# A change to a kernel

A Trainium2 kernel in raw Bass. Each change is traced through the code before it is run; then its result is given, and at the end why.

## The inputs

From the reference program:

~~~python
kernel_name = 'mk_hybrid_d1_jaxref_r8_64d692'
~~~

The reference program's inputs, by name, type and shape:

~~~text
L0_attn_a_x: float32 [16, 256, 128]
L0_attn_a_wq: float32 [128, 128]
L0_attn_a_bq: float32 [128]
L0_attn_a_wk: float32 [128, 128]
L0_attn_a_bk: float32 [128]
L0_attn_a_wv: float32 [128, 128]
L0_attn_a_bv: float32 [128]
L0_attn_a_wo: float32 [128, 128]
L0_attn_a_bo: float32 [128]
L0_attn_b_W_qkv: float32 [128, 384]
L0_attn_b_b_qkv: float32 [384]
L0_attn_b_W_proj: float32 [128, 128]
L0_attn_b_b_proj: float32 [128]
L0_ffn_Wr: float32 [128, 8]
L0_ffn_Wg: float32 [8, 128, 512]
L0_ffn_Wu: float32 [8, 128, 512]
L0_ffn_Wd: float32 [8, 512, 128]
~~~

## The kernel

This version passes the check below. Parts that the changes do not touch are left out, as marked.

~~~python
import struct
from contextlib import ExitStack
import concourse.bass as bass
from concourse import mybir
F32 = mybir.dt.float32
BF16 = mybir.dt.bfloat16
I32 = mybir.dt.int32
ALU = mybir.AluOpType
ACT = mybir.ActivationFunctionType
AX_X = mybir.AxisListType.X
P = 128
B, T, D = 16, 256, 128
H, HD = 16, 8
NBLK = B * T // P
TERMS = 6
ROWS = TERMS * HD
E, HID = 8, 512
HB = HID // P
G = 2
GBLK = NBLK // G
NT = 2 * GBLK + E - 1
CST_DESC, CST_TILE, CST_HEAD, CST_TRIU = 0, E, E + NT, E + NT + P
CST_COLS = CST_TRIU + P
TILES = G * NT
EPS = 1e-5
NEG = -3.0e38
MINUS_ONES = struct.unpack("<f", bytes([0x80, 0xBF, 0x80, 0xBF]))[0]
DEPTH_SCALE = float(12.0 ** -0.5)
PCH = 23
POS = [8 * (h // 8) + 4 * (h % 2) + (h % 8) // 2 for h in range(H)]
RING = 3
RSQRT_MAGIC = float(0x5F3759DF)
def after(eng, sem, value):
    if isinstance(value, int) and value <= 0:
        return
    eng.wait_ge(sem, value)
class Layer:
    pass
def build(nc, A, out):
    with ExitStack() as ctx:
        def sb(name, shape, dt=F32):
            return ctx.enter_context(nc.sbuf_tensor(name, shape, dt))
        def psum(name):
            return ctx.enter_context(nc.psum_tensor(name, [P, 512], F32))
        def sem(name):
            return ctx.enter_context(nc.semaphore(name))
        def dram(name, shape, dt=F32):
            return nc.dram_tensor(name, shape, dt, kind="Internal").ap()
# ... lines 49 to 76 left out
        on = sb("on", [P, D])
# ... lines 78 to 87 left out
        wg = sb("wg", [P, E * HID])
# ... lines 89 to 116 left out
        wgc = [sb(f"wgc{i}", [P, HID]) for i in range(2)]
# ... lines 118 to 142 left out
        r_sem = {n: sem("R_" + n) for n in ["xn", "T_ps", "T", "lg_ps", "lg", "d12", "e12", "pickb", "cnt_ps", "cnt",
                                            "slots", "x"]}
        r_scat = [sem(f"R_scat{g}") for g in range(G)]
        r_gat = [[sem(f"R_gat{g}{q}") for q in range(4)] for g in range(G)]
        f_sem = {n: sem("F_" + n) for n in ["T_ps", "xT", "wg", "wu", "g", "u", "silu", "h", "y_ps", "y"]}
# ... lines 148 to 150 left out
        def link(ins):
            chain[0] += 1
            ins.then_inc(s_chain, 1)
            nc.vector.wait_ge(s_chain, chain[0])
        SEMS = ["w", "w_vo", "wp", "bcol_ps", "bcol", "xs", "xT_ps", "xT", "qk_ps", "qk", "split", "scr_w", "stack",
# ... lines 156 to 158 left out
        def layer(tag, causal):
            L = Layer()
            L.tag, L.causal = tag, causal
            L.s = {n: sem(f"{tag}_{n}") for n in SEMS}
            L.w_in = sb(f"w_in{tag}", [P, 4, D])
            L.w_perm = sb(f"w_perm{tag}", [P, 2, D])
            L.b_in = sb(f"b_in{tag}", [1, 2, D])
            L.b_wide = sb(f"b_wide{tag}", [P, 2, D])
            L.b_perm = sb(f"b_perm{tag}", [1, 2, D])
            L.b_col = sb(f"b_col{tag}", [P, 2])
            L.pe_hook = L.act_hook = L.dve_hook = L.pool_hook = L.sp_hook = None
            return L
        LA = layer("A", True)
        LB = layer("B", False)
        LB.s["pT"] = LB.s["exp"]
        def kcols(L):
            return 384 if L.causal else 512
        def pe_setup(pe, L):
            s = L.s
            pe.wait_ge(s["wp"], 4)
            pe.wait_ge(s_const_dve, 2)
            for o in range(2):
                last = nc.tensor.matmul(psM[:, o:o + 1], L.b_perm[0:1, o, :], ones_row[0:1, 0:1],
                                        start=(o == 0), stop=True, skip_group_check=True)
            last.then_inc(s["bcol_ps"], 1)
# ... lines 184 to 196 left out
        def pe_qk(pe, L, j):
            s = L.s
            after(pe, s["xT"], j + 1)
            for o in range(2):
                last = nc.tensor.matmul(psM[:, o * T:(o + 1) * T], L.w_perm[:, o, :], xT[j % 3][:],
                                        start=(o == 0), stop=True, skip_group_check=True)
            last.then_inc(s["qk_ps"], 1)
        def pe_qsum(pe, L, j):
            s = L.s
            after(pe, s["col"], 4 * j + 2)
            after(pe, s["v"], j - 1)
            after(pe, s["bc"], 2 * (j - 1))
            nc.tensor.matmul(psM[:, 0:T], head_ones, absq[:],
                             start=True, stop=True, skip_group_check=True).then_inc(s["qsum_ps"], 1)
        def pe_rows(pe, L, j):
            s = L.s
            after(pe, s["col"], 4 * j + 4)
            after(pe, s["qsum"], j + 1)
            for i in range(4):
                last = nc.tensor.transpose(psM[0:1, i * P:(i + 1) * P], st[:, i:i + 1], ident[:])
            last.then_inc(s["row_ps"], 1)
# ... lines 218 to 240 left out
            def out_transposes(qb):
                for q in range(4):
                    last = nc.tensor.transpose(psN[:, q * P:(q + 1) * P], oT[:, q, qb * P:(qb + 1) * P], ident[:])
                last.then_inc(s["tO_ps"], 1)
            def out_transpose_on(qb):
                after(pe, s["on"], 2 * bO + qb + 1)
                nc.tensor.transpose(psN[:, 0:P], on[:], ident[:]).then_inc(s["onT_ps"], 1)
            def out_project(qb):
                after(pe, s["onT"], 2 * bO + qb + 1)
                nc.tensor.matmul(psN[:, P:2 * P], onT[:], L.w_in[:, 3, :], start=True, stop=True).then_inc(s["y"], 1)
            def max_transposes(b, u):
                for qb in range(2):
                    src = mxu if L.causal else mx3
                    last = nc.tensor.transpose((psM, psN)[u][0:8, qb * P:(qb + 1) * P], src[:, u, qb, :], ident[:])
                last.then_inc(s["mT"], 1)
# ... lines 256 to 259 left out
                def scores(half):
                    ps, q_, k_ = psS[par], qst[rS], kst[rS]
                    q0 = slice(half * P, half * P + P)
                    n = P if L.causal and half == 0 else T
                    c0 = (P if L.causal else T) * half
                    return nc.tensor.matmul(ps[:, c0:c0 + n], q_[r64, t, q0], k_[r64, t, 0:n],
                                            start=(half == 0), stop=True, skip_group_check=True)
                def scores_t(half):
                    ps, q_, k_ = psT[1 - par], qst[rT], kst[rT]
                    q0 = P if L.causal and half == 1 else 0
                    c0 = T * half
                    return nc.tensor.matmul(ps[:, c0:c0 + T - q0], k_[m64, t, half * P:half * P + P], q_[m64, t, q0:T],
                                            start=True, stop=True, skip_group_check=True)
# ... lines 273 to 362 left out
        def act_setup(act, L):
            act.wait_ge(L.s["bcol_ps"], 1)
            nc.scalar.activation(L.b_col[:], psM[:, 0:2], ACT.Copy).then_inc(L.s["bcol"], 1)
            act.wait_ge(L.s["bcol"], 1)
        def act_xT(act, L, j):
            after(act, L.s["xT_ps"], j + 1)
            after(act, L.s["v_ps"], j - 2)
            nc.scalar.activation(xT[j % 3][:], psM[:, 0:T], ACT.Copy).then_inc(L.s["xT"], 1)
        def act_qk(act, L, j, o):
            s = L.s
            after(act, s["qk_ps"], j + 1)
            after(act, s["split"], 4 * j)
            if not L.causal:
                after(act, s["col"], 4 * j)
            nc.scalar.activation(qk[:, o, :], psM[:, o * T:(o + 1) * T], ACT.Identity,
                                 bias=L.b_col[:, o:o + 1]).then_inc(s["qk"], 1)
        def act_abs(act, L, j):
            after(act, L.s["qk"], 2 * j + 2)
            after(act, L.s["qsum_ps"], j)
            nc.scalar.activation(absq[:], qk[:, 0, :], ACT.Abs).then_inc(L.s["col"], 1)
        def act_sum(act, L, j, i):
            s = L.s
            after(act, s["row_ps"], j)
            after(act, s["col"], 4 * j)
            src = (qk[:, 0, :], qk[:, 1, :], xT[j % 3][:])[i - 1]
            if i == 3:
                after(act, s["xT"], j + 1)
            nc.scalar.activation(junk[:, i - 1, :], src, ACT.Square if i == 1 else ACT.Abs,
                                 accum_out=st[:, i:i + 1]).then_inc(s["col"], 1)
# ... lines 392 to 396 left out
            def split_copy(i):
                after(act, s["qk"], 2 * (j + 1))
                after(act, s["scr_w"], 96 * j)
                after(act, s["split"], 4 * j + 2 * i)
                src = qk if i == 0 else rest
                nc.scalar.activation(part[:, :, i, :], src[:], ACT.Copy).then_inc(s["split"], 1)
            def high_max(b, u, ring):
                after(act, s["mT"], 2 * b + u + 1)
                after(act, s["mscr"], 16 * (2 * b + u))
                if L.causal:
                    nc.scalar.activation(mrow[0:8, 0, :], (psM, psN)[u][0:8, 0:T], ACT.Copy).then_inc(s["m1"], 1)
                else:
                    after(act, s["bc"], 2 * (b + 1))
                    nc.scalar.activation(mrow[0:8, 0, :], (psM, psN)[u][0:8, 0:T], ACT.Identity,
                                         bias=neg_shift[ring][0:8, u:u + 1]).then_inc(s["m1"], 1)
            def evac_oT(b, half):
                after(act, s["PV"], 4 * b + 2 * half + 2)
                after(act, s["tO_ps"], 2 * b)
                nc.scalar.activation(oT[:, 2 * half:2 * half + 2, :], psO[half][:].rearrange("p (a t) -> p a t", a=2),
                                     ACT.Copy).then_inc(s["oT"], 1)
            def evac_onT(qb):
                after(act, s["onT_ps"], 2 * bO + qb + 1)
                after(act, s["y"], 2 * bO + qb)
                nc.scalar.activation(onT[:], psN[:, 0:P], ACT.Copy).then_inc(s["onT"], 1)
# ... lines 421 to 458 left out
        def dve_setup(dve, L):
            s = L.s
            dve.wait_ge(s["w"], 16 * 4)
            for o in range(2):
                nc.vector.tensor_copy(L.w_perm[:, o, :].rearrange("p (a t i) -> p a t i", a=2, t=8),
                                      L.w_in[:, o, :].rearrange("p (t a i) -> p a t i", a=2, t=8)).then_inc(s["wp"], 1)
                nc.vector.tensor_copy(L.b_perm[:, o, :].rearrange("p (a t i) -> p a t i", a=2, t=8),
                                      L.b_in[:, o, :].rearrange("p (t a i) -> p a t i", a=2, t=8)).then_inc(s["wp"], 1)
        def dve_xs(dve, L, j):
            after(dve, L.s["xT_ps"], j)
            for k in range(2):
                blk = 2 * j + k
                ins = nc.vector.tensor_scalar(xs[:, k, :].unsqueeze(1), x[:, bass.ds(blk, 1), :],
                                              mean_rstd[:, bass.ds(blk, 1), 0:1].rearrange("p a b -> p (a b)"),
                                              mean_rstd[:, bass.ds(blk, 1), 1:2].rearrange("p a b -> p (a b)"),
                                              ALU.subtract, ALU.mult)
            ins.then_inc(L.s["xs"], 1)
        def dve_seed(dve, L, b):
            s = L.s
            after(dve, s["pool"], PCH * b + 2)
            nc.vector.tensor_scalar(prow[0:1, 6, :].bitcast(I32), prow[0:1, 4, :].bitcast(I32), 1, None,
                                    ALU.logical_shift_right).then_inc(s["seed"], 1)
            after(dve, s["seed"], 2 * b + 1)
            nc.vector.tensor_scalar(prow[0:1, 7, :].bitcast(I32), prow[0:1, 6, :].bitcast(I32), -1.0,
                                    RSQRT_MAGIC, ALU.mult, ALU.add).then_inc(s["seed"], 1)
        def dve_qmax(dve, L, j):
            after(dve, L.s["qsum_ps"], j + 1)
            after(dve, L.s["row_ps"], j)
            nc.vector.tensor_reduce(st[:, 0:1], psM[:, 0:T], AX_X, ALU.max).then_inc(L.s["qsum"], 1)
# ... lines 488 to 500 left out
        def dve_step(dve, L, j, c, P_, V_, S_, T_, O_):
# ... lines 502 to 504 left out
            C_ = not L.causal and 0 <= j - 1 < B
            def split_rest(i):
                after(dve, s["qk"], 2 * (j + 1))
                after(dve, s["split"], 4 * j + 2 * i + 1)
                o = part[:, :, 2, :] if i else rest[:]
                nc.vector.tensor_tensor(out=o, in0=rest[:] if i else qk[:], in1=part[:, :, i, :],
                                        op=ALU.subtract).then_inc(s["split"], 1)
            def low_max(b, u, ring):
                after(dve, s["m1"], 2 * b + u + 1)
                shift = 0.0 if L.causal else neg_shift[ring][0:8, u:u + 1]
                nc.vector.scalar_tensor_tensor(out=mrow[0:8, 1, :], in0=(psM, psN)[u][0:8, 0:T], scalar=shift,
                                               in1=mrow[0:8, 0, :], op0=ALU.add,
                                               op1=ALU.subtract).then_inc(s["m2"], 1)
            def normalise(qb):
                after(dve, s["tO_ps"], 2 * bO + qb + 1)
                after(dve, s["onT_ps"], 2 * bO + qb)
                o4 = psN[:].rearrange("p (h c) -> p h c", c=32)
                nc.vector.reciprocal(rden[:], o4[:, :, HD]).then_inc(s["rden"], 1)
                after(dve, s["rden"], 2 * bO + qb + 1)
                nc.vector.tensor_tensor(out=on[:].rearrange("p (h c) -> p h c", c=HD), in0=o4[:, :, 0:HD],
                                        in1=rden[:].unsqueeze(2).to_broadcast([P, H, HD]),
                                        op=ALU.mult).then_inc(s["on"], 1)
            def residual(qb):
                after(dve, s["y"], 2 * bO + qb + 1)
                after(dve, s["xb"], bO + 1)
                blk = x[:, bass.ds(2 * bO + qb, 1), :]
                nc.vector.tensor_tensor(out=blk, in0=blk, in1=psN[:, P:2 * P].unsqueeze(1),
                                        op=ALU.add).then_inc(s["x1"], 1)
            for h in range(H):
                if L.causal and ((h == 8 and S_) or (h == 0 and T_)):
                    b, u = (bS, 0) if h == 8 else (bT, 1)
                    after(dve, s["mx"], 16 * b + 8 * u + 8)
                    after(dve, s["mT"], 2 * b + u - 1)
                    nc.vector.tensor_tensor(out=mxu[:, u], in0=mx3[:, u, 0:2, :], in1=mx3[:, u, 0:3:2, :],
                                            op=ALU.max).then_inc(s["mxu"], 1)
                if S_:
# ... lines 541 to 549 left out
                    nc.vector.tensor_reduce(mx3[:, u, 0:n, pos:pos + 1].rearrange("p a b -> p (a b)"),
                                            psS[h % 2][:, 0:kcols(L)].rearrange("p (a k) -> p a k", a=n),
                                            AX_X, ALU.max).then_inc(s["mx"], 1)
                if h == 0 and P_:
                    dve_xs(dve, L, j)
# ... lines 555 to 593 left out
        def pool_xb(pool, L, j):
            after(pool, L.s["xs"], j + 1)
            two = x[:, 2 * j:2 * j + 2, :]
            nc.gpsimd.tensor_tensor(out=two, in0=two, in1=L.b_wide[:, 1, :].unsqueeze(1).to_broadcast([P, 2, D]),
                                    op=ALU.add).then_inc(L.s["xb"], 1)
        def pool_chain(pool, L, b):
# ... lines 600 to 614 left out
            for n, (o, a, b_, op) in enumerate(ops):
                if n > 0:
                    after(pool, s["pool"], PCH * b + n)
                if n == 6:
                    after(pool, s["seed"], 2 * (b + 1))
                nc.gpsimd.tensor_tensor(out=o, in0=a, in1=b_, op=op).then_inc(s["pool"], 1)
        def pool_split(pool, L, j):
            s = L.s
            nothing = zero[:, 0:1].unsqueeze(2).to_broadcast([P, 2, T])
            after(pool, s["qk"], 2 * (j + 1))
            after(pool, s["scr_w"], 96 * j)
            for n, (o, a, b_, op) in enumerate(((part[:, :, 0, :], qk[:], nothing, ALU.add),
                                                (rest[:], qk[:], part[:, :, 0, :], ALU.subtract),
                                                (part[:, :, 1, :], rest[:], nothing, ALU.add),
                                                (part[:, :, 2, :], rest[:], part[:, :, 1, :], ALU.subtract))):
                if n > 0:
                    after(pool, s["split"], 4 * j + n)
                nc.gpsimd.tensor_tensor(out=o, in0=a, in1=b_, op=op).then_inc(s["split"], 1)
        def pool_step(pool, L, j, c, P_, V_, S_, T_, O_):
            s = L.s
# ... lines 635 to 637 left out
            if P_:
# ... lines 639 to 641 left out
                if L.causal and j == 0:
                    for r in range(RING):
                        nc.gpsimd.memset(vp[r][:], 0.0).then_inc(s_mset, 1)
                    pool.wait_ge(s_mset, RING)
                    for r in range(RING):
                        nc.gpsimd.memset(vp[r][:, :, :, HD:HD + 1], 1.0).then_inc(s_mset, 1)
            if not L.causal and 0 <= j - 1 < B:
                pool_chain(pool, L, j - 1)
# ... lines 650 to 655 left out
            if L.causal and T_:
                for h in range(H):
                    after(pool, s["exp"], 16 * bT + h + 1)
                    d = pT[:, (h ^ 1) % 8, 0:384].rearrange("p (a k) -> p a k", a=3)[:, 0:3:2, :]
                    nc.gpsimd.affine_select(out=d, in_=d, compare_op=ALU.is_ge, fill=0.0, base=0,
                                            pattern=[[0, 2], [1, P]], channel_multiplier=-1).then_inc(s["pT"], 1)
                    if L.pool_hook:
# ... lines 663 to 678 left out
        def sp_stack(sp, L, b, o):
            s, r = L.s, b % 3
            if o == 0:
                after(sp, s["scr_w"], 96 * (b + 1))
                after(sp, s["ST"], 16 * (b - 2))
                after(sp, s_mset, 2 * RING)
            st = (qst, kst)[o]
            for par in range(2):
                sp.dma_start(st[r][64 * par:64 * par + ROWS, :, :],
                             scr_part[o, 64 * par:64 * par + 64].rearrange("(t i) r q -> (i r) t q", t=8)
                             ).then_inc(s["stack"], 16)
# ... lines 690 to 692 left out
            def max_rows(b, u, r):
                after(sp, s["m2"], 2 * b + u + 1)
                after(sp, s["mrow"], 32 * (2 * b + u))
                sp.dma_start(scr_m[u], mrow[:]).then_inc(s["mscr"], 16)
                after(sp, s["mscr"], 16 * (2 * b + u + 1))
                for par in range(2):
                    sp.dma_start(qst[r][64 * par + ROWS:64 * par + ROWS + 2, 4 * u:4 * u + 4, :],
                                 scr_m[u, 4 * par:4 * par + 4].rearrange("t k q -> k t q")).then_inc(s["mrow"], 16)
            def beside(point):
                if L.sp_hook:
                    L.sp_hook(sp, j, point)
# ... lines 704 to 718 left out
        def pipeline(step, eng, L, first=0):
            def flags(j):
                return [0 <= j < B] + [0 <= j - d < B for d in (2, 2, 3, 4)]
            for j in range(first, B + 4):
                step(eng, L, j, j % 3, *flags(j))
        def dve_ln_moments(dve, lo, hi):
            for k in range(lo, hi):
                ins = nc.vector.bn_stats(bn6[:, k, :], x[:, k, :])
            link(ins)
            for k in range(lo, hi):
                ins = nc.vector.bn_aggr(mean_rstd[:, k, :], bn6[:, k, :])
            link(ins)
        def dve_ln_stats(dve, lo, hi, done):
            dve_ln_moments(dve, lo, hi)
            dve_ln_root(lo, hi, done)
        def dve_ln_root(lo, hi, done):
            ve, y, a = (nwt[:, i, lo:hi] for i in range(3))
            link(nc.vector.tensor_scalar(ve, mean_rstd[:, lo:hi, 1], EPS, None, ALU.add))
            rsqrt(ve, y, a)
            nc.vector.tensor_copy(mean_rstd[:, lo:hi, 1], y).then_inc(done, 1)
        def rsqrt(v, y, a):
            link(nc.vector.tensor_scalar(a.bitcast(I32), v.bitcast(I32), 1, None, ALU.logical_shift_right))
            link(nc.vector.tensor_scalar(y.bitcast(I32), a.bitcast(I32), -1.0, RSQRT_MAGIC, ALU.mult, ALU.add))
            for _ in range(3):
                link(nc.vector.scalar_tensor_tensor(out=a, in0=y, scalar=-0.5, in1=y, op0=ALU.mult, op1=ALU.mult))
                link(nc.vector.tensor_tensor(out=a, in0=a, in1=v, op=ALU.mult))
                link(nc.vector.scalar_tensor_tensor(out=y, in0=a, scalar=1.5, in1=y, op0=ALU.add, op1=ALU.mult))
        def tiles_done(p, count):
            return 16 * ((count + 1 - p) // 2)
        def ffn_over(eng, l):
            eng.wait_ge(f_sem["y"], TILES * (l + 1))
            for i in range(2):
                eng.wait_ge(f_st[i], tiles_done(i, TILES * (l + 1)))
        def layer_over(eng, L):
            s = L.s
            for name, count in (("x1", 2 * B), ("y", 2 * B), ("exp", 16 * B), ("PV", 4 * B), ("oT", 2 * B),
                                ("onT", 2 * B), ("stack", 64 * B), ("mrow", 64 * B), ("v", B), ("split", 4 * B),
                                ("pT", 16 * B)):
                eng.wait_ge(s[name], count)
        def logit_bank(g, i):
            return psO[0] if g == 1 and i < 3 else psM
        AHEAD = NT + 29
        AHEAD_XS = (AHEAD, AHEAD + 2)
        AHEAD_XT = (AHEAD + 1, AHEAD + 6)
        AHEAD_QK = (AHEAD + 2, AHEAD + 7)
        AHEAD_ABS = (AHEAD + 3, AHEAD + 8)
        AHEAD_QSUM = (AHEAD + 4, AHEAD + 9)
        AHEAD_ROWS = (AHEAD + 5, AHEAD + 10)
        ROUTE_LN, ROUTE_XN, ROUTE_T, ROUTE_LG, ROUTE_PICK, ROUTE_CNT, ROUTE_SLOT = 0, 2, 3, 4, 5, 7, 8
        def dve_ln_at(dve, h, lo, done, times):
            if h < 8:
                for k in (lo + 2 * h, lo + 2 * h + 1):
                    ins = nc.vector.bn_stats(bn6[:, k, :], x[:, k, :])
                if h == 7:
                    link(ins)
            elif h < 10:
                for k in range(lo + 8 * (h - 8), lo + 8 * (h - 7)):
                    ins = nc.vector.bn_aggr(mean_rstd[:, k, :], bn6[:, k, :])
                link(ins)
            elif h == 10:
                dve_ln_root(lo, lo + GBLK, done)
                dve.wait_ge(done, times)
        def dve_tokens(dve, n, lo, hi):
            for k in range(lo, hi):
                nc.vector.tensor_scalar(xn[:, k, :], x[:, k, :], mean_rstd[:, k, 0:1], mean_rstd[:, k, 1:2],
                                        ALU.subtract, ALU.mult).then_inc(r_sem["xn"], 1)
        def pe_tokens(pe, n, i):
            g, r = n % G, r_sem
            pe.wait_ge(r["xn"], GBLK * n + 4 * i + 4)
            if i > 0:
                pe.wait_ge(r["T"], 4 * n + i)
            for m in range(4):
                last = nc.tensor.transpose(psM[:, m * P:(m + 1) * P],
                                           xn[:, g * GBLK + 4 * i + m, :], ident[:])
            last.then_inc(r["T_ps"], 1)
        def pe_logits(pe, n, i):
            g, r = n % G, r_sem
            pe.wait_ge(r["T"], 4 * n + (4 if g == 0 else i + 1))
            for m in range(4):
                k = 4 * i + m
                last = nc.tensor.matmul(logit_bank(g, i)[:, E * k:E * k + E], xnT[i][:, m * P:(m + 1) * P], wr[:],
                                        start=True, stop=True, skip_group_check=True)
            last.then_inc(r["lg_ps"], 1)
        def pe_counts(pe, n):
            r = r_sem
            pe.wait_ge(r["pickb"], n + 1)
            rhs = pickb[:].rearrange("p k e -> p (k e)")
            ps = psM
            nc.tensor.matmul(ps[:, 0:P], triu[:], rhs, start=True, stop=True, skip_group_check=True)
            nc.tensor.matmul(ps[:, P:2 * P], onesb[:], rhs, start=True, stop=True,
                             skip_group_check=True).then_inc(r["cnt_ps"], 1)
        def pe_route(pe, l, k):
            n, free = 2 * l + 1, l * TILES + k + 1
            if k in (ROUTE_T, ROUTE_LG, ROUTE_CNT):
                pe.wait_ge(f_sem["xT"], free)
            if k == ROUTE_T:
                pe_tokens(pe, n, 3)
            if k == ROUTE_LG:
                pe_logits(pe, n, 3)
            if k == ROUTE_CNT:
                pe_counts(pe, n)
            for b in range(2 if l == 0 else 0):
                if k in (AHEAD_XT[b], AHEAD_QK[b], AHEAD_QSUM[b], AHEAD_ROWS[b]):
                    pe.wait_ge(f_sem["xT"], min(free, (l + 1) * TILES))
                if k == AHEAD_XT[b]:
                    pe_xT(pe, LB, b)
                if k == AHEAD_QK[b]:
                    pe_qk(pe, LB, b)
                if k == AHEAD_QSUM[b]:
                    pe_qsum(pe, LB, b)
                if k == AHEAD_ROWS[b]:
                    pe_rows(pe, LB, b)
        def act_tokens(act, n, i):
            r = r_sem
            act.wait_ge(r["T_ps"], 4 * n + i + 1)
            after(act, r["lg_ps"], 4 * (n - 1) + i + 1)
            nc.scalar.activation(xnT[i][:], psM[:], ACT.Copy).then_inc(r["T"], 1)
        def act_weights(act, n):
            r = r_sem
            act.wait_ge(r["d12"], n + 1)
            nc.scalar.activation(e1[:], v12[:, 2, :], ACT.Exp).then_inc(r["e12"], 1)
        def act_route(act, l, k):
            if k == ROUTE_T:
                act_tokens(act, 2 * l + 1, 3)
            if k == ROUTE_CNT:
                act_weights(act, 2 * l + 1)
            for b in range(2 if l == 0 else 0):
                if k == AHEAD_XT[b]:
                    act_xT(act, LB, b)
                if k == AHEAD_QK[b]:
                    act_sum(act, LB, b, 3)
                    act_qk(act, LB, b, 0)
                    act_qk(act, LB, b, 1)
                if k == AHEAD_ABS[b]:
# ... lines 853 to 856 left out
        def dve_counts(dve, n):
            r = r_sem
            dve.wait_ge(r["cnt_ps"], n + 1)
            nc.vector.tensor_copy(counts[:], psM[:, 0:2 * P]).then_inc(r["cnt"], 1)
            dve.wait_ge(r["cnt"], n + 1)
        def dve_logits(dve, n, lo, hi, count):
            r = r_sem
            dve.wait_ge(r["lg_ps"], 4 * n + hi)
            c0, c1 = 4 * E * lo, 4 * E * hi
            nc.vector.tensor_copy(lg[:].rearrange("p k e -> p (k e)")[:, c0:c1],
                                  logit_bank(n % G, hi - 1)[:, c0:c1]).then_inc(r["lg"], 1)
            dve.wait_ge(r["lg"], count)
        def dve_route(dve, l, k):
# ... lines 870 to 883 left out
            if k == ROUTE_CNT:
                dve_counts(dve, n)
            if k == ROUTE_SLOT:
                dve_route_part(dve, n, 2)
            if ROUTE_SLOT < k <= ROUTE_SLOT + 5:
                dve_route_part(dve, n, k - ROUTE_SLOT + 2)
            for b in range(2 if l == 0 else 0):
                if k == AHEAD_QSUM[b]:
# ... lines 892 to 896 left out
        def dve_route_part(dve, n, stage):
            g = n % G
            r = r_sem
            w = wgt[g]
            shape = [P, GBLK, E]
            desc = cst[:, CST_DESC:CST_DESC + E].unsqueeze(1).to_broadcast(shape)
            def wide(a):
                return a.unsqueeze(2).to_broadcast(shape)
            if stage < 2:
                i = stage
# ... lines 907 to 942 left out
                c, d = 0, 1
                for sh in (1, 2, 4):
                    nc.vector.tensor_copy(pc[:, d, 0:sh], pc[:, c, 0:sh])
                    link(nc.vector.tensor_tensor(out=pc[:, d, sh:], in0=pc[:, c, sh:], in1=pc[:, c, :E - sh], op=ALU.add))
                    c, d = d, (2 if d == 1 else 1)
                link(nc.vector.tensor_tensor(out=pc[:, 3, :], in0=end, in1=pc[:, 0, :], op=ALU.subtract))
            if stage == 6:
                link(nc.vector.tensor_tensor(out=b[:], in0=a[:], in1=cnt, op=ALU.subtract))
                link(nc.vector.tensor_tensor(out=a[:], in0=b[:], in1=pre, op=ALU.add))
                link(nc.vector.tensor_tensor(out=b[:], in0=a[:], in1=pc[:, 3, :].unsqueeze(1).to_broadcast(shape),
                                             op=ALU.add))
                for i in range(2):
                    link(nc.vector.tensor_tensor(out=a[:], in0=b[:], in1=pick[i][:], op=ALU.mult))
                    link(nc.vector.tensor_reduce(slotf[:, i, :], a[:], AX_X, ALU.add))
            if stage == 7:
                tile0 = cst[0:1, CST_TILE:CST_TILE + NT]
                link(nc.vector.tensor_tensor(out=cmpt[:], in0=end[0:1].unsqueeze(1).to_broadcast([1, NT, E]),
                                             in1=tile0.unsqueeze(2).to_broadcast([1, NT, E]), op=ALU.is_le))
                link(nc.vector.tensor_reduce(tef[:], cmpt[:], AX_X, ALU.add))
                link(nc.vector.tensor_scalar(tef[:], tef[:], float(E - 1), float(HID), ALU.min, ALU.mult))
                nc.vector.tensor_copy(te[:, g * NT:(g + 1) * NT], tef[:]).then_inc(r["slots"], 1)
                nc.vector.tensor_copy(slot[g][:], slotf[:]).then_inc(r["slots"], 1)
        def pool_scatter(pool, n, pair):
            g, k, i = n % G, pair // 2, pair % 2
            if pair == 0:
                pool.wait_ge(r_sem["slots"], 2 * (n + 1))
            nc.gpsimd.indirect_dma_start(
                xg[g], bass.IndirectOffsetOnAxis(ap=slot[g][:, i, k:k + 1], axis=0),
                xn[:, g * GBLK + k, :], None).then_inc(r_scat[g], 16)
        def pool_gather(pool, n, pair):
            g, k, i = n % G, pair // 2, pair % 2
            if pair == 0:
                for p in range(2):
                    pool.wait_ge(f_st[p], tiles_done(p, NT * (n + 1)))
                if g == 1:
                    pool.wait_ge(r_scat[0], 16 * 2 * GBLK * (n // G + 1))
                    pool.wait_ge(r_scat[1], 16 * 2 * GBLK * (n // G + 1))
            nc.gpsimd.indirect_dma_start(
                gb[g][:, pair, :], None, eo[g],
                bass.IndirectOffsetOnAxis(ap=slot[g][:, i, k:k + 1], axis=0)).then_inc(r_gat[g][k // 4], 16)
        def pool_ffn(pool, l):
            n0 = l * TILES
            for pair in range(2 * GBLK):
                pool.wait_ge(f_sem["y"], n0 + ROUTE_SLOT + 4 + 3 * pair // 4)
                pool_scatter(pool, 2 * l + 1, pair)
            for pair in range(2 * GBLK):
                pool.wait_ge(f_sem["y"], n0 + NT + 2 * pair // 3 + 1)
                pool_gather(pool, 2 * l, pair)
            if l == 0:
                pool_xb(pool, LB, 0)
                pool_split(pool, LB, 0)
                pool_xb(pool, LB, 1)
                pool_chain(pool, LB, 0)
                pool_split(pool, LB, 1)
        def dve_add_expert(n, k, i):
            blk = x[:, bass.ds(k, 1), :]
            w = wgt[0][:, i, bass.ds(k, 1)]
            nc.vector.scalar_tensor_tensor(out=blk, in0=gb[0][:, bass.ds(2 * k + i, 1), :], scalar=w,
                                           in1=blk, op0=ALU.mult, op1=ALU.add).then_inc(r_sem["x"], 1)
        def dve_combine_0(dve, l, k):
            n = 2 * l + 1
            dve_add_expert(n, k, 0)
            dve.wait_ge(r_sem["x"], 2 * GBLK * (n - 1) + 2 * k + 1)
            dve_add_expert(n, k, 1)
        def dve_combine_1(dve, n, q):
            dve.wait_ge(r_gat[1][q], 16 * 8 * (n // G + 1))
            for i in range(2):
                for k in range(4 * q, 4 * q + 4):
                    blk = x[:, GBLK + k, :]
                    nc.vector.scalar_tensor_tensor(out=blk, in0=gb[1][:, 2 * k + i, :], scalar=wgt[1][:, i, k:k + 1],
                                                   in1=blk, op0=ALU.mult, op1=ALU.add).then_inc(r_sem["x"], 1)
                dve.wait_ge(r_sem["x"], 2 * GBLK * n + 8 * q + 4 * (i + 1))
        def tile_loop(step, eng, l, before=None, behind=None):
            for k in range(TILES + 2):
                if before is not None:
                    before(eng, l, k)
                step(eng, l, k, k % 2)
                if behind is not None:
                    behind(eng, l, k)
        def live(k, d):
            return 0 <= k + d < TILES
        def expert(eng, l, t):
            if t == NT:
                eng.wait_ge(r_sem["slots"], 4 * l + 4)
            return eng.value_load(te[0:1, t:t + 1], min_val=0, max_val=(E - 1) * HID)
        def pe_tile(pe, l, k, p):
            f, n0 = f_sem, l * TILES
            def tokens(t, p):
                after(pe, f_ld[p], 8 * (n0 + t - p) + 16)
                after(pe, f["xT"], n0 + t)
                if t == ROUTE_T + 1:
                    after(pe, r_sem["T"], 4 * (2 * l + 2))
                if t == ROUTE_LG + 1:
                    after(pe, r_sem["lg"], 3 * l + 3)
                if t == ROUTE_CNT + 1:
                    after(pe, r_sem["cnt"], 2 * l + 2)
                for b in range(2 if l == 0 else 0):
                    if t == AHEAD_XT[b] + 1:
# ... lines 1041 to 1050 left out
            if live(k, 0):
                after(pe, f["xT"], n0 + k + 1)
                after(pe, f["wg"], n0 + k + 1)
                after(pe, f["silu"], n0 + k - 1)
                for hb in range(HB):
                    cols = slice(hb * P, (hb + 1) * P)
                    last = nc.tensor.matmul(psS[p][:, cols], wgc[p][:, cols], xTt[p][:],
                                            start=True, stop=True, skip_group_check=True)
                last.then_inc(f["g"], 1)
                after(pe, f["wu"], n0 + k + 1)
                after(pe, f["h"], n0 + k - 1)
                for hb in range(HB):
                    cols = slice(hb * P, (hb + 1) * P)
                    last = nc.tensor.matmul(psT[p][:, cols], wuc[p][:, cols], xTt[p][:],
                                            start=True, stop=True, skip_group_check=True)
                last.then_inc(f["u"], 1)
            if live(k, 1):
                tokens(k + 1, 1 - p)
            if live(k, -1):
                e = expert(pe, l, k - 1)
                after(pe, f["h"], n0 + k)
                after(pe, f["y"], n0 + k - 1)
                for hb in range(HB):
                    last = nc.tensor.matmul(psN[:, 0:P], hT[1 - p][:, hb, :], wd[:, bass.ds(e + hb * P, P)],
                                            start=(hb == 0), stop=(hb == HB - 1))
                last.then_inc(f["y_ps"], 1)
        def act_tile(act, l, k, p):
            f, n0 = f_sem, l * TILES
            def tokens(t, p):
                after(act, f["T_ps"], n0 + t + 1)
                after(act, f["u"], n0 + t - 1)
                nc.scalar.activation(xTt[p][:], psM[:, 0:P], ACT.Copy).then_inc(f["xT"], 1)
            def weights(t, p):
                e = expert(act, l, t)
                after(act, f["u"], n0 + t - 1)
                nc.scalar.activation(wuc[p][:], wu[:, bass.ds(e, HID)], ACT.Copy).then_inc(f["wu"], 1)
            if k == 0:
                weights(0, 0)
                tokens(0, 0)
            if live(k, 1):
                weights(k + 1, 1 - p)
            if live(k, 0):
                after(act, f["g"], n0 + k + 1)
                after(act, f["h"], n0 + k - 1)
                nc.scalar.activation(sg[p][:], psS[p][:], ACT.Silu).then_inc(f["silu"], 1)
            if live(k, 1):
                tokens(k + 1, 1 - p)
        def dve_tile(dve, l, k, p):
            f, n0 = f_sem, l * TILES
            def weights(t, p):
                e = expert(dve, l, t)
                after(dve, f["g"], n0 + t - 1)
                nc.vector.tensor_copy(wgc[p][:], wg[:, bass.ds(e, HID)]).then_inc(f["wg"], 1)
            if k == 0:
                weights(0, 0)
            if live(k, -2):
                after(dve, f["y_ps"], n0 + k - 1)
                after(dve, f_st[p], 8 * (n0 + k - 2 - p))
                nc.vector.tensor_copy(ysb[p][:], psN[:, 0:P]).then_inc(f["y"], 1)
            if live(k, 1):
                weights(k + 1, 1 - p)
            if live(k, 0):
                after(dve, f["silu"], n0 + k + 1)
                after(dve, f["u"], n0 + k + 1)
                after(dve, f["y_ps"], n0 + k - 1)
                nc.vector.tensor_tensor(out=hT[p][:].rearrange("p a c -> p (a c)"), in0=sg[p][:], in1=psT[p][:],
                                        op=ALU.mult).then_inc(f["h"], 1)
        def sp_tile(sp, l, k, p, g_load, g_store):
            f, n0 = f_sem, l * TILES
            if k == 0:
                for t in range(2):
                    after(sp, f["T_ps"], n0)
                    sp.dma_start(xin[t][:], xg[0][t * P:(t + 1) * P, :]).then_inc(f_ld[t], 16)
            if live(k, 2):
                row0 = (k + 2 - g_load * NT) * P
                after(sp, f["T_ps"], n0 + k + 1)
                sp.dma_start(xin[p][:], xg[g_load][row0:row0 + P, :]).then_inc(f_ld[p], 16)
            if live(k, -2):
                row0 = (k - 2 - g_store * NT) * P
                after(sp, f["y"], n0 + k - 1)
                sp.dma_start(eo[g_store][row0:row0 + P, :], ysb[p][:]).then_inc(f_st[p], 16)
        block = ctx.enter_context(nc.Block())
        def load_layer(sp, L, weights, biases):
            for i, (w, b) in enumerate(zip(weights, biases)):
                done = L.s["w"] if i < 2 else L.s["w_vo"]
                sp.dma_start(L.w_in[:, i, :], w).then_inc(done, 16)
                row_ = b.rearrange("(a n) -> a n", a=1)
                sp.dma_start(L.b_in[0:1, i, :] if i < 2 else L.b_wide[:, i - 2, :],
                             row_ if i < 2 else row_.to_broadcast([P, D])).then_inc(done, 16)
        def sp_ffn(sp, l):
            def dispatched(g):
                sp.wait_ge(r_scat[g], 16 * 2 * GBLK * (l + 1))
            dispatched(0)
            if l > 0:
# ... lines 1145 to 1155 left out
        def pool_beside(l):
            s = (LA, LB)[l].s
            def hook(pool, j, h):
                if l == 1 and j < 7:
# ... lines 1160 to 1170 left out
                if l == 1 and j == 15 and h == 1:
                    pool.wait_ge(s_ln[2], 1)
                    for k in range(GBLK):
                        nc.gpsimd.tensor_scalar(xn[:, k, :], x[:, k, :], mean_rstd[:, k, 0:1], mean_rstd[:, k, 1:2],
                                                ALU.subtract, ALU.mult).then_inc(r_sem["xn"], 1)
                if l == 1 and j in (17, 18) and h == 0:
                    for i in range(H):
                        pool.wait_ge(s["exp"], 16 * (j - 3) + i + 1)
                        pool_scatter(pool, 2, 16 * (j - 17) + i)
            return hook
        def sp_beside(sp, j, point):
            experts = slice(2 * point, 2 * point + 2)
            if j in (3, 4):
                w, name = ((wg, "L0_ffn_Wg"), (wu, "L0_ffn_Wu"))[j - 3]
                sp.dma_start(w[:].rearrange("p (e h) -> p e h", e=E)[:, experts, :],
                             A[name].rearrange("e c h -> c e h")[:, experts, :]).then_inc(s_wffn, 16)
            if j == 5:
                for e in (2 * point, 2 * point + 1):
                    sp.dma_start(wd[:, e * HID:(e + 1) * HID].rearrange("p (k d) -> p k d", k=HB),
                                 A["L0_ffn_Wd"][e].rearrange("(k p) d -> p k d", p=P)).then_inc(s_wffn, 16)
            if j == 6:
# ... lines 1192 to 1206 left out
        def pe_beside(l):
            L, n = (LA, LB)[l], 2 * l
            def hook(pe, j, h):
                if (j, h) == ((1, 15), (2, 0))[l]:
# ... lines 1211 to 1222 left out
                if j == 16 and h == 8:
                    pe.wait_ge(r_sem["lg"], 3 * l + 1)
                if j == 16 and h == 11:
                    pe.wait_ge(L.s["m2"], 2 * (B - 1) - 1)
                    pe_counts(pe, n)
                    pe.wait_ge(r_sem["cnt"], n + 1)
                if j == 19 and h in (0, 2, 4):
                    if h == 0:
# ... lines 1231 to 1236 left out
                if l == 0 and j == 19 and h == 10:
                    pe.wait_ge(r_sem["slots"], 2)
                    pe_setup(pe, LB)
            return hook
        def act_beside(l):
            def hook(act, j, h):
                if j == 16 and 3 <= h < 7:
                    act_tokens(act, 2 * l, h - 3)
                if j == 16 and h == 11:
                    act_weights(act, 2 * l)
                if j == 19 and h in (1, 3, 5):
                    act_tokens(act, 2 * l + 1, h // 2)
                if l == 0 and j == 19 and h == 14:
                    act_setup(act, LB)
            return hook
        def dve_beside(l):
            n = 2 * l
            def hook(dve, j, h):
# ... lines 1255 to 1273 left out
                if j == 14:
                    if h == 0:
                        dve.wait_ge((LA, LB)[l].s["x1"], GBLK)
                    dve_ln_at(dve, h, 0, s_ln[n], 1)
                if l == 0 and j == 15 and h % 4 == 1:
# ... lines 1279 to 1291 left out
                if j == 18 and h in (6, 8):
                    if h == 6:
                        dve.wait_ge((LA, LB)[l].s["x1"], NBLK - 4)
                        dve_ln_stats(dve, GBLK, NBLK - 4, s_ln[n + 1])
                        dve.wait_ge(s_ln[n + 1], 1)
                    else:
                        dve_tokens(dve, n + 1, GBLK, NBLK - 4)
                if l == 0 and j == 18 and h == 15:
                    dve_setup(dve, LB)
            return hook
        LA.sp_hook = sp_beside
        for l, L in enumerate((LA, LB)):
            L.pe_hook, L.act_hook, L.dve_hook, L.pool_hook = pe_beside(l), act_beside(l), dve_beside(l), pool_beside(l)
        def dve_behind(dve, l, k):
# ... lines 1306 to 1317 left out
        def dve_ln_tail(dve, l, i):
            if i == 0:
                dve.wait_ge(r_sem["x"], 2 * GBLK * (2 * l + 1))
            for h in ((0, 1, 2, 3, 4), (5, 6, 7, 8), (9, 10))[i]:
                dve_ln_at(dve, h, 0, s_lnB, 1)
        @block.sync
        def _(sp):
            sp.dma_start(x[:, 0:4, :], x_dram[:, 0:4, :]).then_inc(s_xin, 16)
            load_layer(sp, LA, [A["L0_attn_a_w" + c] for c in "qkvo"], [A["L0_attn_a_b" + c] for c in "qkvo"])
            sp.dma_start(x[:, 4:GBLK, :], x_dram[:, 4:GBLK, :]).then_inc(s_xrest, 16)
            sp.dma_start(x[:, GBLK:, :], x_dram[:, GBLK:, :]).then_inc(s_xlast, 16)
            sp.dma_start(cst[:], A["const"]).then_inc(s_cst, 16)
            pipeline(sp_step, sp, LA)
            sp_ffn(sp, 0)
            pipeline(sp_step, sp, LB, 2)
            sp_ffn(sp, 1)
            sp.wait_ge(r_sem["x"], 2 * GBLK * 3)
            sp.dma_start(out_dram[:, 0:GBLK, :], x[:, 0:GBLK, :]).then_inc(s_out, 16)
            for q in range(4):
                lo = GBLK + 4 * q
                sp.wait_ge(r_sem["x"], 2 * GBLK * 3 + 8 * (q + 1))
                sp.dma_start(out_dram[:, lo:lo + 4, :], x[:, lo:lo + 4, :]).then_inc(s_out, 16)
            sp.wait_ge(s_out, 16 * 5)
        @block.gpsimd
        def _(pool):
            nc.gpsimd.memset(ident[:], 0.0).then_inc(s_const, 1)
            nc.gpsimd.memset(trib[:], 0.0).then_inc(s_const, 1)
            pool.wait_ge(s_const, 2)
            nc.gpsimd.affine_select(out=ident[:], in_=ident[:], compare_op=ALU.not_equal, fill=1.0, base=0,
                                    pattern=[[-1, P]], channel_multiplier=1).then_inc(s_const, 1)
            nc.gpsimd.affine_select(out=trib[:], in_=trib[:], compare_op=ALU.is_ge, fill=NEG, base=0,
                                    pattern=[[-1, P]], channel_multiplier=1).then_inc(s_const, 1)
            for r in range(RING):
                if r == 0:
                    nc.gpsimd.memset(zero[:], 0.0).then_inc(s_zero, 1)
                ins = nc.gpsimd.memset(kst[r][:].rearrange("p t q -> p (t q)").bitcast(F32), MINUS_ONES)
            pipeline(pool_step, pool, LA)
            pool_ffn(pool, 0)
            pool.wait_ge(s_half, 2)
# ... lines 1357 to 1361 left out
        def _(act):
            act_setup(act, LA)
            pipeline(act_step, act, LA)
            for l in range(2):
                layer_over(act, (LA, LB)[l])
                act.wait_ge(r_sem["slots"], 4 * l + 2)
                tile_loop(act_tile, act, l, before=act_route)
                if l == 0:
                    ffn_over(act, 0)
                    act.wait_ge(r_sem["x"], 2 * GBLK)
                    pipeline(act_step, act, LB, 2)
        @block.vector
        def _(dve):
# ... lines 1375 to 1379 left out
            nc.vector.tensor_copy(identb[:], ident[:]).then_inc(s_const_dve, 1)
            dve_setup(dve, LA)
            pipeline(dve_step, dve, LA)
            for l in range(2):
                layer_over(dve, (LA, LB)[l])
                dve_logits(dve, 2 * l + 1, 0, 3, 3 * l + 2)
                dve.wait_ge(r_sem["slots"], 4 * l + 2)
                tile_loop(dve_tile, dve, l, before=dve_route, behind=dve_behind)
                if l == 0:
# ... lines 1389 to 1392 left out
        def _(pe):
            pe.wait_ge(s_const, 4)
            pe_setup(pe, LA)
            pipeline(pe_step, pe, LA)
            for l in range(2):
                layer_over(pe, (LA, LB)[l])
                pe.wait_ge(r_sem["slots"], 4 * l + 2)
                pe.wait_ge(LB.s["bcol"], 1)
                tile_loop(pe_tile, pe, l, before=pe_route)
                if l == 0:
                    ffn_over(pe, 0)
                    pipeline(pe_step, pe, LB, 2)
def constants():
    import numpy as np
    c = np.zeros((P, CST_COLS), np.float32)
    c[:, CST_DESC:CST_DESC + E] = E - np.arange(E)
    c[:, CST_TILE:CST_TILE + NT] = P * np.arange(NT)
    p = np.arange(P)
    c[:, CST_HEAD:CST_HEAD + P] = p[:, None] // HD == p[None, :] // HD
    c[:, CST_TRIU:CST_TRIU + P] = p[:, None] < p[None, :]
    return c
_INS = ['L0_attn_a_x', 'L0_attn_a_wq', 'L0_attn_a_bq', 'L0_attn_a_wk', 'L0_attn_a_bk', 'L0_attn_a_wv',
        'L0_attn_a_bv', 'L0_attn_a_wo', 'L0_attn_a_bo', 'L0_attn_b_W_qkv', 'L0_attn_b_b_qkv',
        'L0_attn_b_W_proj', 'L0_attn_b_b_proj', 'L0_ffn_Wr', 'L0_ffn_Wg', 'L0_ffn_Wu', 'L0_ffn_Wd']
_OUTS = [((16, 256, 128), 'float32')]
def kernel(**inputs):
# ... lines 1419 to 1424 left out
    for name in _INS:
        a = _np.ascontiguousarray(inputs[name])
        arrays[f"in_{name}"] = a
        args[name] = nc.dram_tensor(f"in_{name}", a.shape, _mybir.dt.from_np(a.dtype), kind="ExternalInput").ap()
    arrays["in_const"] = constants()
    args["const"] = nc.dram_tensor("in_const", (P, CST_COLS), F32, kind="ExternalInput").ap()
    shape, dtype = _OUTS[0]
    out = nc.dram_tensor("out_0", shape, _mybir.dt.from_np(_np.dtype(dtype)), kind="ExternalOutput").ap()
# ... lines 1433 to 1436 left out
~~~

## The check

Each version is built for the chip and then run in the instruction-level simulator with its race detector on. The run must end, and the outputs must be finite and agree with the reference within bounds. A version can fail by a data race, a semaphore race, a deadlock, NaN or inf, wrong values, a read of memory that it has not written, or a refusal by the build. The simulator fills memory that was never written with NaN and refuses most reads of bytes that still belong to an earlier tile. The race detector takes semaphore waits and drains, with what follows from them, as order. Queue order serves between TensorE's matmuls and transposes, except in the row-tile case below; on another engine it does not order a compute instruction's write after an earlier compute instruction's read, whatever the distance. It also counts as data races, when nothing orders them, two engines on one PSUM bank and 32-partition quadrant, reads included; two matmuls from different row tiles of one tiling mode into one bank and quadrant; and two Pool instructions in which different Q7 cores both read or both write the same 16 partitions, the cores being counted from each operand's start partition. A wait on an engine's compute instruction covers its earlier compute instructions. Most reads of SBUF or PSUM bytes last written under another tensor's name are refused, padding included.

## Change 1, to the kernel above

~~~diff
--- before.py
+++ after.py
@@ -807,6 +807,7 @@
             nc.tensor.matmul(ps[:, 0:P], triu[:], rhs, start=True, stop=True, skip_group_check=True)
             nc.tensor.matmul(ps[:, P:2 * P], onesb[:], rhs, start=True, stop=True,
                              skip_group_check=True).then_inc(r["cnt_ps"], 1)
+        POOL_COPIES = ROUTE_SLOT + 5
         def pe_route(pe, l, k):
             n, free = 2 * l + 1, l * TILES + k + 1
             if k in (ROUTE_T, ROUTE_LG, ROUTE_CNT):
@@ -982,6 +983,12 @@
                 bass.IndirectOffsetOnAxis(ap=slot[g][:, i, k:k + 1], axis=0)).then_inc(r_gat[g][k // 4], 16)
         def pool_ffn(pool, l):
             n0 = l * TILES
+            pool.wait_ge(r_sem["slots"], 4 * l + 2)
+            pool.wait_ge((LA, LB)[l].s["mx"], 16 * B)
+            for t in range(POOL_COPIES):
+                e = expert(pool, l, t)
+                after(pool, f_sem["g"], n0 + t - 1)
+                nc.gpsimd.tensor_copy(wgc[t % 2][:], wg[:, bass.ds(e, HID)]).then_inc(f_sem["wg"], 1)
             for pair in range(2 * GBLK):
                 pool.wait_ge(f_sem["y"], n0 + ROUTE_SLOT + 4 + 3 * pair // 4)
                 pool_scatter(pool, 2 * l + 1, pair)
@@ -1098,7 +1105,10 @@
         def dve_tile(dve, l, k, p):
             f, n0 = f_sem, l * TILES
             def weights(t, p):
+                if t < POOL_COPIES:
+                    return
                 e = expert(dve, l, t)
+                after(dve, f["wg"], n0 + t)
                 after(dve, f["g"], n0 + t - 1)
                 nc.vector.tensor_copy(wgc[p][:], wg[:, bass.ds(e, HID)]).then_inc(f["wg"], 1)
             if k == 0:
~~~

### Trace

1. The hunks.
 - `POOL_COPIES = ROUTE_SLOT + 5` = 13, set before any caller.
 - `pool_ffn` gains waits on `slots` and `mx`, then 13 `expert` loads from `te` and 13 Pool copies `wg` -> `wgc[t % 2]`, each raising `f_sem["wg"]`.
 - DVE `weights` returns for t < 13. Later trips gain `after(dve, f["wg"], n0 + t)`.

2. Legality and names. `wgc` is `[P, HID]` fp32 in SBUF and `wg` is `[P, E * HID]` in SBUF, so Pool meets no PSUM. `bass.ds(e, HID)` with e at most 7*512 = 3584 ends at 4096, the width. No tensor is added. Both operands start at partition 0, so each Q7 core keeps its own 16 partitions.

3. Is `te` written before Pool loads it? Stage 7 writes `te` for g = 0 and both increments of n = 2l bring `slots` to 2(2l+1) = 4l+2, the value Pool awaits. For t <= 12 the load stays below NT = 39, while the n = 2l+1 write covers 39..77. The next rewrite of 0..38 comes in layer 1 from DVE, which has waited for `wg` >= 13 at t = 13. A wait on the Pool copy covers its earlier loads.

4. Does a copy overwrite weights in use? At l = 0, t = 0 and t = 1 need no `g`. At t = 2, `g` >= 1 means tile 0's matmuls have read `wgc[0]`. At t = 12, `g` >= 11 means tile 10 is done. In layer 1, n0 = 78: t = 0 waits `g` >= 77, tile 76, the last user of slot 0; t = 1 waits 78, tile 77. Slots agree.

5. The handover. DVE at t = 13 waits `wg` >= 13 and `g` >= 12, then writes `wgc[1]`; Pool's last write there was t = 11, read by tile 11. At t = 14 it waits `wg` >= 14 and `g` >= 13, after Pool's t = 12 in `wgc[0]`. Both orders are explicit.

6. Can two engines' increments of `wg` meet one wait? In layer 0, values 1..13 come from Pool alone; DVE's 14 follows `wg` >= 13. In layer 1, Pool's 79 follows `slots` >= 6, which DVE raises after its layer 0 loop, whose last copy gave 78 and was consumed by PE before `ffn_over`. PE's wait `n0 + k + 1` therefore has one source each time.

7. Does PE lose an order it got from DVE's copy? `matmul(psS[p]...)` writes banks that DVE reduced through `tensor_reduce(mx3..., psS[h % 2])`. `layer_over` does not list `mx`. Formerly the wait on `wg` implied DVE had finished those reads. Now Pool waits `mx` >= 16 * B = 256 before its first copy, and PE waits for that copy, so the read remains ordered before tiles 0 and 1. The count is reachable: 16 reductions for each of 16 batches.

8. Other banks. `psT` gets its first write after `wu` and the same `wg`; printed DVE code reads it only for `hT`, whose reuse has `after(pe, f["h"], ...)`. The down product into `psN` waits `h` >= n0 + k, a DVE increment that follows the attention reads. `dve_logits` reads `psO[0]` before the loop; the tile loop's `g`, `u` and `y_ps` products do not use that bank. `psM` token writes preceded the `wg` wait already, and `tokens` keeps its `lg` and `cnt` waits.

9. Did DVE need the removed `g` waits? At each k it still waits `silu` and `u` >= n0 + k + 1 for `hT`, and `u` follows `g` on PE. This is stronger than the dropped wait for the following trip. At k = 0 the dropped values were already met.

10. Could Pool wait for ever? Copy 12 needs `g` >= n0 + 11, which needs copies up to 10. Scatters start only at `y` >= n0 + 12, and they feed group 1, whose first load is at tile 39. `pe_route` at k = 3, 4, 7 needs `xn`, `T` and `pickb`, none from Pool's FFN work. DVE's t = 13 wait falls in trip 12, after Pool can run freely. No cycle appears.

11. Is `wg` loaded before Pool reads it? The DMAs raise `s_wffn` at SP j = 3. The one wait on `s_wffn` is in an omitted line, in a hook. Printed DVE main-line code from the pipeline's end to `weights(0, 0)` has none, so the order must arise in the earlier pipeline or through another engine. Pool joins DVE late, through `slots` and all of `mx`. Whether that point follows the hidden wait is not shown, and nothing printed contradicts it.

12. Forecast. PE's first write of `psS`, now released by Pool, is ordered after DVE's reads by `layer_over`'s wait `x1` >= 2 * B, and through `pool.wait_ge((LA, LB)[l].s["mx"], 16 * B)` too. The handover is closed by `after(dve, f["wg"], n0 + t)`. The hidden `s_wffn` wait is the residual doubt. A pass is expected.

Verdict before the run: it passes the check (chance of passing: 80 in 100).

### Result

The version passed the check. It also gave the right result on a Trainium2 chip.

## Why change 1 passed

A near version failed with a semaphore race:

~~~text
SemaphoreRace: DVE (I-12383) increments semaphore 143:F_wg from 13 to 14 and is not ordered after PE (I-21164)'s wait for it >= 13, which can be met by Pool (I-2459) (incremented it to 13) and also by this update: on hardware the wait may pass after either.
~~~

From that version to this one:

~~~diff
--- before.py
+++ after.py
@@ -1109,4 +1109,5 @@
                     return
                 e = expert(dve, l, t)
+                after(dve, f["wg"], n0 + t)
                 after(dve, f["g"], n0 + t - 1)
                 nc.vector.tensor_copy(wgc[p][:], wg[:, bass.ds(e, HID)]).then_inc(f["wg"], 1)
~~~

The split of one counter between two engines is the place most easily broken. Pool makes copies 0 to 12 and raises `F_wg` to 13 in layer 0; DVE makes copy 13 and raises it to 14.

In the near version DVE held only `after(dve, f["g"], n0 + t - 1)` at t = 13, so `g` >= 12. That proves tile 11's gate matmuls are done, but says nothing of Pool's copy for tile 12. PE's wait for tile 12, `after(pe, f["wg"], n0 + k + 1)`, is the one for >= 13. The message says DVE's 13 to 14 update and Pool's update to 13 could both meet it. On the chip the 13th increment to land could be DVE's, and PE could read `wgc[0]` before Pool filled it (not run).

`after(dve, f["wg"], n0 + t)` makes DVE issue copy 13 only after the count is 13. Only Pool can then meet that wait. The rule behind the message: an increment that a wait does not count, and that could meet it in place of a counted one, must be ordered after that wait or after the increments that the wait counts.

The other order looked at is PE's write of `psS` after DVE's reductions of attention scores from it, which `layer_over`'s wait `x1` >= 2 * B gives already. DVE's first weight copy used to imply that order too; `pool.wait_ge((LA, LB)[l].s["mx"], 16 * B)` now carries it through Pool as well.

The trace in hindsight. The forecast was right. Steps 5 and 6 decided it: they give the handover at t = 13 two explicit waits and each PE wait a single source. Step 7 counted the 16 * 16 = 256 reductions of the `psS` order through Pool, an order that `layer_over`'s `x1` wait gives too. Recounted: NT = 39, TILES = 78, slots 2 and 6, `g` >= 77 and 78 for layer 1's first two copies. Step 11 rested on a left-out `s_wffn` wait, and step 8 in part on left-out lines of `tokens`; the pass settles both for the simulator's checks, and the chip run shows a right result there.

To carry over. When the first increments of a semaphore move to another engine, check at the handover that the second engine's first increment is ordered after the first one's last count, or after the waits which that count meets, since a wait on a different semaphore may cover only an earlier tile. Check also which PSUM reads the old engine's increment used to order.
